# A change to a kernel

A Trainium2 kernel in raw Bass. Each change is traced through the code before it is run; then its result is given, and at the end why.

## The inputs

From the reference program:

~~~python
kernel_name = 'mk_decoder_preln_d2_seqx_r8_778fd9'
~~~

The reference program's inputs, by name, type and shape:

~~~text
x: float32 [128, 64, 128]
ctx_1024: float32 [128, 64, 128]
mask_Bx1xS2_bk0: bool [128, 1, 64]
L0_attn_wq: float32 [128, 128]
L0_attn_bq: float32 [128]
L0_attn_wk: float32 [64, 128]
L0_attn_bk: float32 [64]
L0_attn_wv: float32 [64, 128]
L0_attn_bv: float32 [64]
L0_attn_wo: float32 [128, 128]
L0_attn_bo: float32 [128]
L0_attn_ln_g: float32 [128]
L0_attn_ln_b: float32 [128]
L0_xattn_Wq: float32 [128, 128]
L0_xattn_bq: float32 [128]
L0_xattn_Wk: float32 [128, 128]
L0_xattn_bk: float32 [128]
L0_xattn_Wv: float32 [128, 128]
L0_xattn_bv: float32 [128]
L0_xattn_We: float32 [128, 256]
L0_xattn_be: float32 [128]
L0_ffn_gamma: float32 [128]
L0_ffn_beta: float32 [128]
L0_ffn_w_q: float32 [2048, 128]
L0_ffn_keys: float32 [8, 32, 2, 128]
L0_ffn_key_in: float32 [1024, 128]
L0_ffn_key_out: float32 [1024, 128]
L1_attn_q_w: float32 [128, 128]
L1_attn_q_b: float32 [128]
L1_attn_k_w: float32 [128, 128]
L1_attn_k_b: float32 [128]
L1_attn_v_w: float32 [128, 128]
L1_attn_v_b: float32 [128]
L1_attn_o_w: float32 [128, 128]
L1_attn_o_b: float32 [128]
L1_xattn_W_out: float32 [128, 128]
L1_xattn_scale: float32 []
L1_xattn_log_C: float32 []
L1_ffn_router_w: float32 [128, 8]
L1_ffn_up_w: float32 [8, 128, 512]
L1_ffn_down_w: float32 [8, 512, 128]
~~~

## The kernel

This version passes the check below. Parts that the changes do not touch are left out, as marked.

~~~python
from contextlib import ExitStack
import numpy as np
import concourse.bass as bass
from concourse import mybir
P = 128
SEQ = 64
HEADS = 16
DH = P // HEADS
PAIRS = HEADS // 2
SETS = 2
PER_SET = HEADS // SETS
PARTS = 3
# ... lines 13 to 16 left out
NKEY = 32
BLOCK = 32
PH = 8
TOPK = 8
NEXP = NKEY * NKEY
CHUNKS = NEXP // P
# ... lines 23 to 47 left out
        self.t, self.u, self.pair = t, u, pair
    def now(self, base=0):
        return self.t + (base + 1)
    def before(self, n, base=0):
        return self.t + (base + 1 - n)
# ... lines 53 to 58 left out
def need(eng, sem, value):
    if isinstance(value, int) and value <= 0:
        return
    eng.wait_ge(sem, value)
def tile_col(block, T):
    return block.rearrange("p (t o) -> p t o", o=1)[:, T.t, :]
def staggered(nc, eng, tiles, segments, unrolled=0):
    lag = max(l for l, _ in segments)
    peel = max(lag + 2 + lag % 2, unrolled)
    for s in range(peel):
        for l, seg in segments:
            if s >= l:
                seg(Tile(s - l, (s - l) % 2, (s - l) // 2))
    with nc.Fori(peel // 2, tiles // 2, engines=[eng.engine]) as i:
        for u in range(2):
            for l, seg in segments:
                seg(Tile(2 * i + (u - l), (u - l) % 2, i + (u - l) // 2))
    for s in range(tiles, tiles + lag):
        for l, seg in segments:
            if s - l < tiles:
                seg(Tile(s - l, (s - l) % 2, (s - l) // 2))
def build(nc, x, ctxT, ctx, mask, consts, rows, cols, wq0, wk0, wv0, wo0, xWq, xWk, xWvT, xWeT, wqk, keysT, key_inT,
          key_out, wq1, wk1, wv1, wo1, wout, scal, router, up, down, out):
    NT = x.shape[0] // P
    NG = NT // GROUP
    with ExitStack() as es:
        def sb(name, shape, dt=F32):
            return es.enter_context(nc.sbuf_tensor(name, shape, dt))
        def sem(name):
            return es.enter_context(nc.semaphore(name))
# ... lines 89 to 99 left out
        Mk = sb("Mk", [P, 2 * PH * NKEY])
# ... lines 101 to 128 left out
        ident = C("ident")
        WORK = 19200
        work_space = ExitStack()
        w8 = work_space.enter_context(nc.sbuf_tensor("w8", [P, 2 * NEXP], F32))
# ... lines 133 to 139 left out
        kin = w8[:, 0:NEXP]
        kout = w8[:, 1024:2048].rearrange("p (c d) -> p c d", c=CHUNKS)
        top = [0]
        def carve(n):
            a = top[0]
            top[0] += n
            assert top[0] <= WORK, top[0]
            return work[:, a:a + n]
# ... lines 148 to 170 left out
        rqk = carve(2 * PH * P).rearrange("p (n d) -> p n d", n=2 * PH)
        rkey = carve(2 * PH * NKEY).rearrange("p (n d) -> p n d", n=2 * PH)
# ... lines 173 to 192 left out
        NS = PH * NKEY
        BEST = 2 * PH * TOPK
# ... lines 195 to 198 left out
        DIFF = carve(2 * (BEST + 2 * NS)).rearrange("p (u n) -> p u n", u=2)
        EX = carve(2 * (BEST + 5 * NS)).rearrange("p (u n) -> p u n", u=2)
        V8 = carve(2 * BEST).rearrange("p (u n k) -> p u n k", u=2, k=TOPK)
        CD = carve(PH * PAIRED).rearrange("p (h n) -> p h n", h=PH)
        T8 = carve(2 * PH * TOPK).rearrange("p (u h k) -> p u h k", u=2, k=TOPK)
# ... lines 204 to 218 stand in the diff
        def keys_diff(u):
            return DIFF[:, u, BEST:].rearrange("p (s h k) -> p s h k", s=2, h=PH)
        def keys_of(u):
            return EX[:, u, BEST:BEST + 2 * NS].rearrange("p (s h k) -> p s h k", s=2, h=PH)
        def best_of(u):
            return EX[:, u, 0:BEST].rearrange("p (s h k) -> p s h k", s=2, h=PH)
        def terms_of(u):
            return EX[:, u, BEST + NS:BEST + 5 * NS].rearrange("p (n h k) -> p n h k", n=4, h=PH)
        WIDE_Y, REST, DEEP_X = 1, 2, 3
        FAR = 2.0 ** 100
        NEXT_BELOW = 1.0 - 2.0 ** -24
        chosen_terms = XY[:, 2:6].rearrange("p n h k -> p (n h) k")
# ... lines 231 to 237 stand in the diff
        RING = 2
        SLOTS = 4
        STEPS = 2 * MOE
        AHEAD = 4
# ... lines 242 to 260 left out
        h_up = sb("h_up", [P, RING, 2, WIDE], F32R)
        w_low, d_low = sb("w_low", [P, MOE, HID], F32R), sb("d_low", [P, MOE, HC, P], F32R)
        h_low = sb("h_low", [P, RING, 2, WIDE], F32R)
        assert RING * 2 * WIDE == after_aTg
        sb("routing_work", [P, lg_end - after_aTg])
        a_up, a_low = sb("a_up", [P, 2, WIDE], F32R), sb("a_low", [P, 2, WIDE], F32R)
        gT = sb("gates_turned", [P, 2, WIDE])
        prod, acc, GB = sb("weighted", [P, WIDE]), sb("summed", [P, 2, WIDE]), sb("gates_spread", [P, SLOTS, WIDE])
        assert lg_end + (7 + SLOTS) * WIDE >= attn_end
        w_up, d_up = sb("w_up", [P, MOE, HID], F32R), sb("d_up", [P, MOE, HC, P], F32R)
        assert lg_end + 4 * WIDE + 2 * MOE * HID + (5 + SLOTS) * WIDE <= WORK
        gate_rows = nc.dram_tensor("gate_rows", [NT // QUAD, MOE, WIDE], F32).ap()
        ps = es.enter_context(nc.psum_tensor("ps", [P, 8, 512], F32))
        def bank(b, a, n=P):
            return ps[:, b, a:a + n]
        psS = ps[:, 0:2, :].rearrange("p b (n k) -> p (b n) k", k=SEQ)
        psPT = ps[:, 2:4, :]
        psST = ps[:, 0:2, :]
# ... lines 279 to 285 left out
        psOh = ps[:, 7, 0:PAIRS * 2 * (DH + 1)].rearrange("p (i b d) -> p i b d", i=PAIRS, b=2)
        def group_bank(b, n=P):
            return ps[:, b, 0:GROUP * n].rearrange("p (t d) -> p t d", t=GROUP)
        psE, psVT, psSx, psVx, psAx, psXT, psXO = (group_bank(0), group_bank(1), group_bank(2, SEQ), group_bank(3), group_bank(4),
                                                   group_bank(5), group_bank(6))
        psAg, psYg = [group_bank(4), group_bank(5)], [group_bank(6), group_bank(7)]
        psRg = [group_bank(6, MOE), group_bank(7, MOE)]
        psBN = group_bank(7)
        psTurn, psRoute = group_bank(6), group_bank(6, MOE)
# ... lines 295 to 301 stand in the diff
        psD = [bank(4 + n, 0, WIDE) for n in range(2)]
        gates_of = t64[:, 0:8, :].rearrange("p n t -> p (n t)")[:, 0:2 * QUAD * MOE].rearrange("p (u t n) -> p u t n", u=2, t=QUAD)
        psGT = ps[0:MOE, 7, 0:WIDE]
        psB = bank(7, 0, WIDE).rearrange("p (t d) -> p t d", t=QUAD)
        cTv = cT[:, :].rearrange("p (t b q) -> p t b q", b=2, q=SEQ)
        cTt = cT[:, :].rearrange("p (t d) -> p t d", d=P)
        xTt = xT_all.rearrange("p (t d) -> p t d", d=P)
        cT_quad = cT[:, :].rearrange("p (t d) -> p t d", d=WIDE)
        xs_quad = xs[:, :, :].rearrange("p (s t) d -> p s t d", t=QUAD)
        xs_g, o_g, xT_g, cT_g = by_group(xs), by_group(o_all), by_group(xTt), by_group(cTt)
# ... lines 312 to 322 left out
        phase = sem("phase_ready")
# ... lines 324 to 347 left out
        cand_ready, cand_seen, far_ready, rest_ready, terms_ready = (
            sem("candidates_ready"), sem("candidates_seen"), sem("far_ready"), sem("rest_ready"), sem("terms_ready"))
        rank_seen, keys_turned = sem("rank_seen"), sem("keys_turned")
        less_second, in2_ready, top_ready, hot_ready = (
            sem("less_second"), sem("in_top2_ready"), sem("top_ready"), sem("one_hot_ready"))
# ... lines 353 to 360 stand in the diff
        up_done, hid_ready, h_up_ready, h_split, down_done = (
            sem("up_done"), sem("hidden_ready"), sem("hidden_up_ready"), sem("hidden_split"), sem("down_done"))
        gb_in = [sem(f"gates_spread{n}_in") for n in range(SLOTS)]
        prod_ready, acc_done, back_done, out_ready = sem("prod_ready"), sem("acc_done"), sem("back_done"), sem("out_ready")
        PHASE = dict(attn0=1, norm0=2, out0=3, cross0=4, memory=5, attn1=6, cross1=7, routing=8, experts=9)
# ... lines 366 to 374 left out
        def _(sp):
# ... lines 376 to 390 left out
            for n in range(X_PARTS):
                part = slice(n * NT // X_PARTS, (n + 1) * NT // X_PARTS)
                sp.dma_start(xs[:, part, :], xv[:, part, :]).then_inc(x_in[n], 16)
            for dst, src in loads:
                sp.dma_start(dst, src).then_inc(loaded, 16)
            sp.dma_start(cT[:, :], ctxT).then_inc(ctx_loaded, 16)
            sp.wait_ge(phase, PHASE["norm0"])
            sp.dma_start(kin, key_inT).then_inc(tables, 16)
# ... lines 399 to 404 stand in the diff
            sp.wait_ge(phase, PHASE["cross1"])
            ctx_v, ctxT_v = ctx.rearrange("(t p) d -> t p d", p=P), ctxT.rearrange("p (t c) -> t p c", c=P)
            def ctx_load(T):
                need(sp, vb_ready, T.before(2, ATTN["cross1"]))
                sp.dma_start(ctile[:, T.u, :], ctx_v[T.t]).then_inc(ctx_in[T.u], 16)
            def keys_load(T):
                need(sp, sT_done, T.before(2))
                sp.dma_start(ctx_keys[:, T.u, :], ctxT_v[T.t]).then_inc(keys_in[T.u], 16)
            staggered(nc, sp, NT, [(0, ctx_load), (0, keys_load)])
            ov = out.rearrange("(t p) d -> p t d", p=P)
            def keep_gate_rows(T):
                sp.wait_ge(gT_ready, T.now())
                sp.dma_start(gate_rows[T.t], gT[0:MOE, T.u, :]).then_inc(rows_out, 16)
            def spread_gates(T):
                sp.wait_ge(rows_out, T.step(16, 16))
                for e in range(MOE):
                    need(sp, prod_ready, T.step(MOE, e + 1 - SLOTS))
                    sp.dma_start(GB[:, e % SLOTS, :], gate_rows[T.t, e].unsqueeze(0).to_broadcast([P, WIDE])).then_inc(gb_in[e % SLOTS], 16)
            def store(T):
                sp.wait_ge(out_ready, T.now())
                sp.dma_start(ov.rearrange("p (s t) d -> p s t d", t=QUAD)[:, T.t], xs_quad[:, T.t]).then_inc(stored, 16)
            staggered(nc, sp, NT // QUAD, [(0, keep_gate_rows), (0, spread_gates), (2, store)])
            sp.wait_ge(stored, 16 * (NT // QUAD))
        @block.gpsimd
        def _(pool):
# ... lines 430 to 437 left out
            pool.tensor_tensor(part_rows, ident[:, 0:PARTS], ident[:, SEQ:SEQ + PARTS], ALU.add)
            pool.tensor_copy(bias_parts[:, 0], R("bv0")).then_inc(bias_step, 1)
            pool.wait_ge(bias_step, 1)
            pool.tensor_tensor(bias_rest[:, 0], R("bv0"), bias_parts[:, 0], ALU.subtract).then_inc(bias_step, 1)
# ... lines 442 to 444 left out
            pool.tensor_tensor(bias_rest[:, 1], bias_rest[:, 0], bias_parts[:, 1], ALU.subtract).then_inc(bias_step, 1)
# ... lines 446 to 451 left out
            pool.tensor_tensor(bias_rest[:, 0], bias_rest[:, 0], bias_rest[:, 2], ALU.add).then_inc(bias_step, 1)
            pool.wait_ge(bias_step, 6)
            pool.tensor_tensor(bias_b[:, :], bias_b[:, :], bias_rest[:, 0], ALU.add).then_inc(bias_ready, 1)
# ... lines 455 to 464 left out
            def add_output_bias(T):
                pool.wait_ge(xn_ready, T.now(NORM["attn0"]))
                pool.tensor_tensor(xs[:, T.t, :], xs[:, T.t, :], R("bo0"), ALU.add).then_inc(x_biased, 1)
            pool.wait_ge(phase, PHASE["attn0"])
            staggered(nc, pool, NT, [(0, spread(ATTN["attn0"])), (0, add_output_bias)])
# ... lines 470 to 472 left out
            def moments(T):
# ... lines 474 to 481 left out
                pool.tensor_tensor(total, st[:, :, 1], st[:, :, 4], ALU.add)
                pool.tensor_tensor(apart, st[:, :, 1], st[:, :, 4], ALU.subtract)
                pool.tensor_tensor(square, st[:, :, 2], st[:, :, 5], ALU.add).then_inc(moment_step, 1)
# ... lines 485 to 487 left out
                pool.tensor_scalar(square, square, 1.0 / P, EPS, ALU.mult, ALU.add).then_inc(moment_step, 1)
# ... lines 489 to 491 left out
                pool.tensor_tensor(square, square, apart, ALU.add).then_inc(moment_step, 1)
# ... lines 493 to 499 left out
            staggered(nc, pool, NG, [(0, moments)])
            pool.wait_ge(phase, PHASE["memory"])
            def candidates(T):
# ... lines 503 to 506 left out
                pool.tensor_tensor(CD[:, :, 0:TOP2 * TOPK].rearrange("p h (i j) -> p h i j", i=TOP2),
                                   x[:, :, 0:TOP2].unsqueeze(3).to_broadcast([P, PH, TOP2, TOPK]),
                                   y.unsqueeze(2).to_broadcast([P, PH, TOP2, TOPK]), ALU.mult)
                pool.tensor_tensor(CD[:, :, TOP2 * TOPK:].rearrange("p h (i j) -> p h i j", i=DEEP),
                                   x[:, :, TOP2:].unsqueeze(3).to_broadcast([P, PH, DEEP, TOP2]),
                                   y[:, :, 0:TOP2].unsqueeze(2).to_broadcast([P, PH, DEEP, TOP2]), ALU.mult).then_inc(cand_ready, 1)
            def terms(T):
                u = T.u
# ... lines 515 to 530 stand in the diff
                pool.tensor_tensor(deep, rest, second[:, 1], ALU.mult).then_inc(terms_ready, 1)
# ... lines 532 to 539 stand in the diff
            def ctx_values(T):
                u = T.u
                pool.wait_ge(ctx_in[u], T.pair * 16 + 16)
                need(pool, pv_done, T.before(2, ATTN["cross1"]))
                need(pool, w_split, T.before(LATER + 1))
# ... lines 545 to 557 left out
            def lower_weights(T):
# ... lines 559 to 562 left out
                pool.tensor_tensor(w_low_parts[:, T.t], up_parts[:, T.t], w_up_parts[:, T.t], ALU.subtract)
                pool.tensor_tensor(d_low_parts[:, T.t], down_parts[:, T.t], d_up_parts[:, T.t], ALU.subtract).then_inc(w_split, 1)
            staggered(nc, pool, NT, [(0, ctx_values), (LATER, lower_weights)])
        @block.scalar
        def _(act):
            act.wait_ge(loaded, 16 * N_LOADS)
            act.activation(sc[:, 2:3], sc[:, 1:2], ACT.Exp).then_inc(bound_ready, 1)
            act.activation(maskq_b[:, :], C("mask_q"), ACT.Copy)
            act.activation(maskk_b[:, :, :].rearrange("p g c -> p (g c)"), C("mask_k"), ACT.Copy).then_inc(masks_ready, 1)
            act.wait_ge(folds_done, 1)
            act.activation(small[:, A1, :], bank(0, 0), ACT.Copy)
            act.activation(small[:, A2, :], bank(0, P), ACT.Copy)
            act.activation(sc[:, 30:31], bank(5, 0, 1), ACT.Copy)
            act.activation(Mk[:, :], ps[:, 1, :], ACT.Copy).then_inc(folds_ready, 1)
# ... lines 577 to 579 left out
            def copy_aT(base, projected, projected_base):
                def seg(T):
                    act.wait_ge(aT_raw, T.now(base))
                    need(act, projected, T.before(2, projected_base))
                    act.activation(aT[:, T.u, :], psA, ACT.Copy).then_inc(aT_ready, 1)
# ... lines 585 to 590 left out
            def copy_probsT(base, half):
                def seg(T):
# ... lines 593 to 595 left out
                    act.activation(PT[:, T.u, half * 512:half * 512 + 512], psPT[:, half, :], ACT.Copy).then_inc(turned_ready, 1)
# ... lines 597 to 611 left out
            def copy_v(base):
                def seg(T):
                    act.wait_ge(v_done, T.now(base))
                    need(act, pv_done, T.before(2, base))
                    for h in range(2):
                        part = slice(SEQ * h, SEQ * h + SEQ)
                        ins = act.activation(VBp[part, T.u, :, :, h, 0:DH], psV[part, :].rearrange("p (b i d) -> p b i d", b=2, i=PAIRS), ACT.Copy)
# ... lines 619 to 628 left out
            def copy_oT(base):
                def seg(T):
                    act.wait_ge(oT_done, T.now(base))
                    need(act, y_done, T.before(2, PROJ["cross1"]))
                    act.activation(OT[:, T.u, :], psOT, ACT.Copy).then_inc(oT_ready, 1)
# ... lines 634 to 636 left out
            act.wait_ge(phase, PHASE["attn0"])
            b0 = ATTN["attn0"]
            staggered(nc, act, NT, [(6, copy_probsT(b0, 1)), (5, exps(b0)), (2, copy_aT(NORM["attn0"], v_done, b0)), (0, scaled_rows),
# ... lines 640 to 647 left out
            staggered(nc, act, NG, [(0, squares)])
# ... lines 649 to 653 left out
            staggered(nc, act, NG, [(1, copy_ints)])
            deviations(5)
            act.wait_ge(phase, PHASE["cross0"])
            def copy_xnT(T):
                act.wait_ge(aT_raw, T.now(NORM["cross0"]))
                need(act, e_done, T.before(2))
                act.activation(aTg[:, T.u], psAx, ACT.Copy).then_inc(aT_ready, 1)
# ... lines 661 to 668 left out
            def x_exps(T):
# ... lines 670 to 672 left out
                act.activation(Vt[:, u], psVx, ACT.Copy).then_inc(v_ready, 1)
# ... lines 674 to 680 left out
            def copy_pT(T):
                act.wait_ge(pT_raw, T.now())
                need(act, xo_done, T.before(2))
                act.activation(PBT[:, T.u], psXT, ACT.Copy).then_inc(pT_ready, 1)
# ... lines 685 to 691 left out
            def keep_xT(T):
                act.wait_ge(bn_raw, T.now())
                act.activation(xT_g[:, T.t], psBN, ACT.Copy).then_inc(bn_ready, 1)
            staggered(nc, act, NG, [(1, copy_xnT), (3, copy_pT), (2, x_exps), (1, entangle), (6, keep_xT), (5, normed_rows)])
# ... lines 696 to 698 left out
            act.activation(KI.rearrange("p (j i) -> p i j", j=NKEY), kin.rearrange("p (i j) -> p i j", j=NKEY), ACT.Copy).then_inc(keys_turned, 1)
            deviations(6, 1)
            act.wait_ge(phase, PHASE["memory"])
            def normed(T):
                need(act, sim_done, T.before(2))
                act.activation(xb[:, T.u, :], xTt[:, T.t, :], ACT.Identity, scale=sc[:, 13:14], bias=sc[:, 14:15])\
                    .then_inc(xb_ready, 1)
            def key_exps(T):
# ... lines 707 to 709 left out
                act.activation(EX[:, T.u, 0:BEST + 2 * NS], DIFF[:, T.u], ACT.Exp).then_inc(ex_ready, 1)
            def exps_before_gelu(T):
                if T.u == 1:
                    key_exps(T)
            def exps_after_gelu(T):
                if T.u == 0:
                    key_exps(T)
            def best_one_hot(T):
                act.wait_ge(d_ready, T.now())
                need(act, scaled_ready, T.before(2))
                act.activation(hots[:, :, T.u], keys_diff(T.u), ACT.Relu, scale=FAR, bias=1.0).then_inc(top_ready, 1)
            def scaled_one_hots(T):
                u = T.u
                act.wait_ge(hot_ready, T.now())
                act.wait_ge(rz_ready, T.now())
                need(act, sides_ready, T.before(1))
                for h in range(PH):
                    ins = act.activation(one_hot_sides[:, :, :, h, :], one_hots_of(u)[:, :, :, h, :], ACT.Copy, scale=RZ[:, u, h:h + 1])
                ins.then_inc(scaled_ready, 1)
            def above_floor(T):
                u = T.u
                act.wait_ge(floor_ready, T.now())
                act.wait_ge(terms_ready, T.now())
                need(act, xy_ready, T.before(1))
                for h in range(PH):
# ... lines 735 to 744 stand in the diff
            b1 = ATTN["attn1"]
            staggered(nc, act, NT, [(3, copy_probsT(b1, 1)), (0, copy_aT(NORM["attn1"], v_done, b1)), (5, turned_output), (2, exps(b1)),
                                    (0, copy_k("attn1")), (0, copy_q("attn1")), (1, copy_v(b1)), (2, copy_probsT(b1, 0))])
            deviations(8)
            act.wait_ge(experts_in, 32)
            for e in range(0, MOE, 2):
                act.activation(w_up[:, e:e + 2].rearrange("p e h -> p (e h)"), up_w[:, e:e + 2].rearrange("p e h -> p (e h)"), ACT.Copy)
            for e in range(0, MOE, 2):
                ins = act.activation(d_up[:, e:e + 2].rearrange("p e c d -> p (e c d)"),
                                     down_w[:, e:e + 2].rearrange("p e c d -> p (e c d)"), ACT.Copy)
            ins.then_inc(w_step, 1)
            act.wait_ge(phase, PHASE["cross1"])
# ... lines 757 to 765 left out
            staggered(nc, act, NT, [(2, tanhs), (4, copy_oT(OUTT["cross1"])), (2, bounded_exps)])
            deviations(9)
            act.wait_ge(phase, PHASE["routing"])
            def keep_aT(g, bank):
                act.wait_ge(aT_raw, NORM["routing"] + g + 1)
                act.activation(cT_g[:, g], bank, ACT.Copy).then_inc(aT_ready, 1)
# ... lines 772 to 782 left out
            def upper_half(T, k):
# ... lines 784 to 786 left out
                act.activation(h_up[:, n], hid[n], ACT.Copy).then_inc(h_up_ready, 1)
# ... lines 788 to 798 left out
            staggered(nc, act, NT // QUAD, [(0, of(gelu, 0)), (0, of(upper_half, 0)), (0, between)], unrolled=BESIDE + 1)
        @block.tensor
        def _(pe):
# ... lines 802 to 806 left out
            for n in range(2 * PH):
# ... lines 808 to 812 left out
            def transposed(base, banks):
                def seg(T):
                    pe.wait_ge(xn_ready, T.now(base))
                    need(pe, aT_ready, T.before(len(banks), base))
                    for t in range(GROUP):
                        ins = pe.transpose(banks[T.u % len(banks)][:, t, :], xng[:, T.u, t, :], ident)
                    ins.then_inc(aT_raw, 1)
                return seg
            def transposed_beside_q(name, nbase):
                base = ATTN[name]
                def seg(T):
# ... lines 824 to 827 left out
                    pe.transpose(psA, xn[:, T.u, :], ident).then_inc(aT_raw, 1)
# ... lines 829 to 884 left out
            def scoresT(base):
                def seg(T):
                    u = T.u
                    pe.wait_ge(keys_in[u], T.pair * 16 + 16)
# ... lines 889 to 935 left out
            def outputT(base, nbase):
                def seg(T):
                    pe.wait_ge(o_ready, T.now(base))
                    if base == ATTN["cross1"]:
                        need(pe, oT_ready, T.before(1, OUTT["cross1"]))
                        pe.sem_inc(pe_seen, 1)
                        for b in range(2):
                            for h in range(2):
                                side = slice(SEQ * h, SEQ * h + SEQ)
                                ins = pe.matmul(psOT[side, SEQ * b:SEQ * b + SEQ], O[side, T.u, 0, SEQ * b:SEQ * b + SEQ], ident[side, side],
                                                start=True, stop=True)
                    else:
                        need(pe, oT_ready, T.before(1, OUTT["attn1"]))
                        pe.wait_ge(kc_ready, T.ahead(4, base, NT))
                        ins = pe.transpose(psOT1, O[:, T.u, 0], ident)
# ... lines 951 to 963 left out
            pe.wait_ge(phase, PHASE["attn0"])
            pe.wait_ge(bias_ready, 1)
            n0 = NORM["attn0"]
            staggered(nc, pe, NT, [(0, transposed_beside_q("attn0", n0)), (2, project_v("attn0", n0, small[:, WV0, :], bias_b)),
                                   (1, project_q("attn0", n0, wq0_s)), (4, values_of_pairs(b0)), (3, probsT(b0, 0)),
                                   (0, project_k("attn0", n0, wk0_s)), (3, probsT(b0, 1)), (1, scores(b0, False))])
            pe.wait_ge(phase, PHASE["out0"])
# ... lines 971 to 976 left out
            staggered(nc, pe, NG, [(1, transposed(NORM["out0"], psAg)), (2, project_ints)])
            pe.wait_ge(phase, PHASE["cross0"])
# ... lines 979 to 986 left out
            def x_scores(T):
# ... lines 988 to 997 left out
                for t in range(GROUP):
                    ins = pe.transpose(psVx[:, t, :], VT[:, u, t, :], ident)
                ins.then_inc(v_raw, 1)
            def x_probsT(T):
                pe.wait_ge(p_ready, T.now())
                need(pe, pT_ready, T.before(1))
                for t in range(GROUP):
                    ins = pe.transpose(psXT[:, t, :], PB[:, T.u, t, :], ident)
# ... lines 1006 to 1013 left out
            def turn_rows_bn(T):
                pe.wait_ge(bn_xn, T.now())
                need(pe, bn_ready, T.before(1))
                for t in range(GROUP):
                    ins = pe.transpose(psBN[:, t, :], yg[:, T.u, t, :], ident)
                ins.then_inc(bn_raw, 1)
            staggered(nc, pe, NG, [(2, x_scores), (1, transposed(NORM["cross0"], [psAx])), (6, turn_rows_bn), (3, x_probsT), (1, entangled),
                                   (3, x_values)])
            pe.wait_ge(phase, PHASE["memory"])
            pe.wait_ge(tables, 16 * (1 + P // NKEY))
            pe.wait_ge(keys_turned, 1)
            def key_scores(T):
                pe.wait_ge(xb_ready, T.now())
                need(pe, d_ready, T.before(1))
                need(pe, back_ready, T.before(5))
# ... lines 1029 to 1036 stand in the diff
                pe.wait_ge(sides_ready, T.now())
                need(pe, back_ready, T.before(1))
                pe.sem_inc(pe_seen, 1)
                for n in range(BLOCK):
                    for g in range(P // BLOCK):
# ... lines 1042 to 1060 stand in the diff
            staggered(nc, pe, NT, [
                (7, out_project(oT_ready, OUTT["attn1"], PROJ["attn1"], lambda u: OT[:, u, :], small[:, WO1, :], (vb_ready, 4, b1))),
                (4, values_of_pairs(b1)), (2, project_v("attn1", n1, small[:, WV1, :], None)), (3, probsT(b1, 0)), (5, outputT(b1, n1)),
                (0, transposed_beside_q("attn1", n1)), (3, probsT(b1, 1)), (1, scores(b1, True)), (0, project_k("attn1", n1, wk1_s[:, :])),
                (0, project_q("attn1", n1, wq1_s[:, :]))])
            b2 = ATTN["cross1"]
            pe.wait_ge(phase, PHASE["cross1"])
            n2 = NORM["cross1"]
            def place_q(T):
                pe.wait_ge(xn_ready, T.now(n2))
                need(pe, aT_ready, T.before(1, n2))
                pe.transpose(psXQ, xn[:, T.u, :], ident).then_inc(aT_raw, 1)
            staggered(nc, pe, NT, [
                (5, out_project(oT_ready, OUTT["cross1"], PROJ["cross1"], lambda u: OT[:, u, :], small[:, WOUT, :])), (3, values_of_heads(b2)),
                (0, place_q), (1, scoresT(b2)), (3, outputT(b2, n2))])
            pe.wait_ge(phase, PHASE["routing"])
            def turn_rows(g, bank):
                pe.wait_ge(xn_ready, NORM["routing"] + g + 1)
                for t in range(GROUP):
                    ins = pe.transpose(bank[:, t, :], cT_g[:, g, t, :], ident)
# ... lines 1081 to 1117 left out
            def turn_gates(T):
# ... lines 1119 to 1121 left out
                for t in range(QUAD):
                    ins = pe.transpose(psGT[:, t * P:t * P + P], gates_of[:, T.u, t, :], ident)
# ... lines 1124 to 1136 left out
            def back(T):
# ... lines 1138 to 1140 left out
                for t in range(QUAD):
                    ins = pe.transpose(psB[:, t, :], acc[:, T.u, t * P:t * P + P], ident)
# ... lines 1143 to 1162 left out
            staggered(nc, pe, NT // QUAD, [(1, ups(0)), (2, downs(STEPS - 2)), (1, ups(1)), (2, downs(STEPS - 1)), (1, turn_first), (0, turn_later),
                                           (1, between(2, 10)), (2, back), (1, between(10, STEPS))])
        @block.vector
        def _(dve):
            seen = [0]
            def rsqrt(dst, src, width=NT):
                seen[0] += 1
                dve.tensor_scalar(t64[:, 0, 0:width], src, EPS, None, ALU.add).then_inc(var_ready, 1)
# ... lines 1171 to 1276 left out
            dve.sem_inc(phase, 1)
            def quantised_rows(T):
# ... lines 1279 to 1281 left out
                dve.tensor_scalar(xn[:, u, :], xn[:, u, :], MAGIC, -MAGIC, ALU.add, ALU.add).then_inc(xn_step, 1)
# ... lines 1283 to 1314 left out
            def less_maxima(base, g):
                def seg(T):
# ... lines 1317 to 1319 left out
                    dve.tensor_tensor(set_of(PQ, T.u, g), psS[:, heads, :],
                                      mx[:, T.u, heads].unsqueeze(2).to_broadcast([P, PER_SET, SEQ]), ALU.subtract).then_inc(less_max, 1)
# ... lines 1322 to 1342 left out
            def add_output(T):
                dve.wait_ge(y_done, T.now(PROJ["cross1"]))
                dve.tensor_tensor(xs[:, T.t, :], psXY, xs[:, T.t, :], ALU.add).then_inc(y_used, 1)
            def biased_output(T):
                need(dve, res_ready, T.before(2))
                dve.wait_ge(y_done, T.now(PROJ["attn1"]))
                dve.tensor_tensor(ytmp[:, T.u, :], psY, R("bo1"), ALU.add).then_inc(y_used, 1)
            def add_biased(T):
                dve.wait_ge(y_used, T.now(PROJ["attn1"]))
                dve.tensor_tensor(xs[:, T.t, :], xs[:, T.t, :], ytmp[:, T.u, :], ALU.add).then_inc(res_ready, 1)
# ... lines 1353 to 1365 left out
            dve.sem_inc(phase, 1)
# ... lines 1367 to 1388 left out
            dve.sem_inc(phase, 1)
            quant_g, back_g = group_cols(s_in[:, 0, :]), group_cols(s_in[:, 1, :])
            def quantised_output(T):
                u = T.u
                need(dve, aT_raw, T.before(2, NORM["out0"]))
                for t in range(GROUP):
                    ins = dve.tensor_scalar(xng[:, u, t, :], o_g[:, T.t, t, :], quant_g[:, T.t, t:t + 1], MAGIC, ALU.mult, ALU.add)
                ins.then_inc(xn_ready, 1)
            def scaled_projection(T):
                dve.wait_ge(y_done, T.now(PROJ["out0"]))
                for t in range(GROUP):
                    ins = dve.scalar_tensor_tensor(out=xs_g[:, T.t, t, :], in0=psYg[T.u][:, t, :], scalar=back_g[:, T.t, t:t + 1],
                                                   in1=xs_g[:, T.t, t, :], op0=ALU.mult, op1=ALU.add)
# ... lines 1402 to 1408 left out
            staggered(nc, dve, NG, [(0, quantised_output), (2, scaled_projection), (3, stats_of_added)])
# ... lines 1410 to 1413 left out
            dve.sem_inc(phase, 1)
            def x_maxima(T):
# ... lines 1416 to 1420 left out
                dve.tensor_tensor(SX[:, u], psSx, xden[:, 0, u, :].unsqueeze(2).to_broadcast([P, GROUP, SEQ]), ALU.subtract)\
                    .then_inc(nmx_ready, 1)
            def x_sums(T):
                u = T.u
                dve.wait_ge(p_ready, T.now())
                dve.tensor_reduce(xden[:, 1, u, :], PB[:, u], X, ALU.add).then_inc(rden_ready, 1)
                dve.wait_ge(rden_ready, T.now())
                dve.reciprocal(xden[:, 2, u, :], xden[:, 1, u, :]).then_inc(xrec_ready, 1)
            def add_cross(T):
# ... lines 1430 to 1432 left out
                for t in range(GROUP):
                    ins = dve.scalar_tensor_tensor(out=xs_g[:, T.t, t, :], in0=psXO[:, t, :], scalar=xden[:, 2, u, t:t + 1],
                                                   in1=xs_g[:, T.t, t, :], op0=ALU.mult, op1=ALU.add)
# ... lines 1436 to 1444 left out
            staggered(nc, dve, NG, [(2, x_maxima), (7, feature_stats), (3, x_sums), (4, add_cross), (0, normed_groups(NORM["cross0"]))])
# ... lines 1446 to 1453 left out
            dve.tensor_tensor(sc[:, 14:15], K("beta"), sc[:, 29:30], ALU.subtract)
            dve.drain()
            dve.sem_inc(phase, 1)
            sim = psSim.rearrange("p (n k) -> p n k", k=NKEY)
            def top_keys(T):
# ... lines 1459 to 1461 left out
                for n in range(2 * PH):
                    ins = dve.max(V8[:, T.u, n, :], sim[:, n, :])
                ins.then_inc(v8_ready, 1)
            def less_best(T):
# ... lines 1466 to 1469 left out
                dve.tensor_tensor(keys_diff(u), sim.rearrange("p (s h) k -> p s h k", s=2), top.to_broadcast([P, 2, PH, NKEY]),
                                  ALU.subtract).then_inc(d_ready, 1)
            def best_less(T):
# ... lines 1473 to 1476 left out
                dve.tensor_tensor(best_diff(u), best, best[:, :, :, 0:1].to_broadcast([P, 2, PH, TOPK]), ALU.subtract)\
                    .then_inc(best_less_ready, 1)
            def top_pairs(T):
# ... lines 1480 to 1482 left out
                for h in range(PH):
                    ins = dve.max(T8[:, T.u, h, :], CD[:, h, :])
                ins.then_inc(t8_ready, 1)
            def pair_floors(T):
# ... lines 1487 to 1489 left out
            def pair_sums(T):
                need(dve, rz_ready, T.before(2))
                dve.wait_ge(t8_ready, T.now())
                dve.tensor_reduce(Z[:, T.u, :], T8[:, T.u], X, ALU.add).then_inc(z_ready, 1)
            def pair_shares(T):
                need(dve, scaled_ready, T.before(2))
                dve.wait_ge(z_ready, T.now())
                dve.reciprocal(RZ[:, T.u, :], Z[:, T.u, :]).then_inc(rz_ready, 1)
            def chosen(T):
# ... lines 1499 to 1503 left out
            def turn_sides(T):
                dve.wait_ge(xy_ready, T.now())
                dve.wait_ge(scaled_ready, T.now())
                need(dve, spread_done, T.before(2))
                dve.transpose(XT[:, T.u], x_side)
# ... lines 1509 to 1521 stand in the diff
            def stats_with_memory(T):
# ... lines 1523 to 1530 stand in the diff
            bias_columns("bq1", "bk1")
            dve.drain()
            dve.sem_inc(phase, 1)
            b1 = ATTN["attn1"]
            staggered(nc, dve, NT, [(0, normed_beside_spread(NORM["attn1"])), (5, head_sums(b1)), (8, add_biased), (5, normalised(b1, OUTT["attn1"])),
# ... lines 1536 to 1541 left out
            dve.sem_inc(phase, 1)
# ... lines 1543 to 1562 left out
            staggered(nc, dve, NT, [(0, normed_rows(NORM["cross1"])), (1, spread_queries), (5, add_output), (5, stats_of_sum), (3, normalised_heads)])
            row_moments()
            rsqrt(rs[:, :], var)
            dve.sem_inc(phase, 1)
            def normed_in_place(g):
                for t in range(GROUP):
                    ins = dve.tensor_scalar(cT_g[:, g, t, :], xs_g[:, g, t, :], mean_g[:, g, t:t + 1], rs_g[:, g, t:t + 1],
                                            ALU.subtract, ALU.mult)
# ... lines 1571 to 1577 left out
            def less_largest(tiles):
                n = tiles.stop - tiles.start
                dve.drain()
                dve.tensor_tensor(le[:, tiles], lg[:, tiles], l8[:, tiles, 0:1].to_broadcast([P, n, MOE]), ALU.subtract).then_inc(lg_less_max, 1)
                dve.tensor_tensor(lw[:, tiles], lg[:, tiles], l8[:, tiles, MOE_K - 1:MOE_K].to_broadcast([P, n, MOE]), ALU.is_ge)
            def shares(n, tiles):
# ... lines 1584 to 1588 left out
                dve.tensor_reduce(lz[:, 0, tiles], lw[:, tiles], X, ALU.add)
# ... lines 1590 to 1594 left out
            def halves(T):
# ... lines 1596 to 1600 left out
                dve.tensor_tensor(a_low[:, u, :], cT_quad[:, T.t, :], a_up[:, u, :].bitcast(F32), ALU.subtract).then_inc(a_split, 1)
# ... lines 1602 to 1631 left out
            def lower_half(T, k):
# ... lines 1633 to 1635 left out
                dve.tensor_tensor(h_low[:, n], hid[n], h_up[:, n].bitcast(F32), ALU.subtract).then_inc(h_split, 1)
            def added(T, e):
# ... lines 1638 to 1641 left out
                else:
                    dve.tensor_tensor(acc[:, T.u, :], acc[:, T.u, :], prod[:, :], ALU.add).then_inc(acc_done, 1)
# ... lines 1644 to 1661 left out
            def add_experts(T):
                dve.wait_ge(back_done, T.now())
                dve.tensor_tensor(xs_quad[:, T.t], xs_quad[:, T.t], psB, ALU.add).then_inc(out_ready, 1)
# ... lines 1665 to 1740 left out
~~~

## The check

Each version is built for the chip and then run in the instruction-level simulator with its race detector on. The run must end, and the outputs must be finite and agree with the reference within bounds. A version can fail by a data race, a semaphore race, a deadlock, NaN or inf, wrong values, a read of memory that it has not written, or a refusal by the build. The simulator fills memory that was never written with NaN and refuses most reads of bytes that still belong to an earlier tile.

## Change 1, to the kernel above

~~~diff
--- before.py
+++ after.py
@@ -204,15 +204,16 @@
         Z = carve(2 * PH).rearrange("p (u h) -> p u h", u=2)
         FLOOR = carve(2 * PH).rearrange("p (u h) -> p u h", u=2)
         RZ = carve(2 * PH).rearrange("p (u h) -> p u h", u=2)
-        hots = carve(3 * 2 * NS).rearrange("p (r s h k) -> p s r h k", r=3, s=2, h=PH)
-        IN2 = hots[:, :, 2]
+        hots = carve(4 * 2 * NS).rearrange("p (r s h k) -> p s r h k", r=4, s=2, h=PH)
+        IN2 = [hots[:, :, 2 + u] for u in range(2)]
         KI = carve(NEXP)
         sides = carve(8 * NS)
         XY = sides.rearrange("p (k n h) -> p n h k", n=8, h=PH)
         XT = carve(2 * NEXP).rearrange("p (u k t) -> p u k t", u=2, k=NKEY)
         YT = carve(2 * NEXP).rearrange("p (u k t) -> p u k t", u=2, k=NKEY)
         WT = carve(NEXP)
-        HT = carve(2 * NEXP).rearrange("p (u c d) -> p u c d", u=2, c=CHUNKS)
+        HT = carve(2 * NEXP).rearrange("p (u n) -> p u n", u=2)
+        XH = carve(2 * P).rearrange("p (u d) -> p u d", u=2)
         HG = w8[:, 0:NEXP].rearrange("p (c d) -> p c d", c=CHUNKS)
         def best_diff(u):
             return DIFF[:, u, 0:BEST].rearrange("p (s h k) -> p s h k", s=2, h=PH)
@@ -231,7 +232,7 @@
         one_hot_sides = sides.rearrange("p (k a r h) -> p a r h k", a=4, r=2, h=PH)[:, 0:4:3]
         x_side, y_side = [sides.rearrange("p (k a n) -> p k a n", k=NKEY, a=4)[:, :, a:4:2] for a in range(2)]
         def one_hots_of(u):
-            return hots[:, :, u:3:2 - u]
+            return hots[:, :, u:4:2]
         HC = HID // P
         QUAD = 4
         WIDE = QUAD * P
@@ -295,7 +296,7 @@
         psW = ps[:, 0:2, :].rearrange("p q (k t) -> p q k t", k=NKEY)
         psABOVE = ps[:, 2:4, :].rearrange("p q (n h k) -> p (q n) h k", n=2, h=PH)
         psG = ps[:, 4:6, :].rearrange("p b (c d) -> p (b c) d", d=P)
-        psH = ps[:, 6:8, :].rearrange("p b (c d) -> p (b c) d", d=P)
+        psH = ps[:, 6:8, :]
         psM = bank(4, 0)
         psSim = ps[:, 0, :]
         psU = [ps[:, 2 * n:2 * n + 2, :] for n in range(RING)]
@@ -353,8 +354,9 @@
         scaled_ready, best_less_ready = sem("scaled_one_hots_ready"), sem("best_less_ready")
         share_ready, xy_ready, sides_ready, spread_done, back_ready, back_turned = (
             sem("share_ready"), sem("xy_ready"), sem("sides_ready"), sem("spread_done"), sem("back_ready"), sem("back_turned"))
-        h_done, h_ready, hg_ready, m_done = sem("h_done"), sem("h_ready"), sem("hg_ready"), sem("m_done")
+        h_done, h_ready, gated_ready, hg_ready, m_done = sem("h_done"), sem("h_ready"), sem("gated_ready"), sem("hg_ready"), sem("m_done")
         y_used_x, y_used_m = sem("xout_used"), sem("memory_used")
+        raw_in = [sem("raw_tile0_in"), sem("raw_tile1_in")]
         lg_done, lg_ready, lg_less_max, le_ready = sem("lg_done"), sem("lg_ready"), sem("lg_less_max"), sem("le_ready")
         a_step, a_split, w_step, w_split = sem("a_step"), sem("a_split"), sem("w_step"), sem("w_split")
         g_turned, gT_ready, g_ready, rows_out = sem("gates_turned_done"), sem("gates_turned_ready"), sem("gates_taken"), sem("gate_rows_out")
@@ -399,6 +401,11 @@
             for j in range(P // NKEY):
                 sp.dma_start(kout[NKEY * j:NKEY * j + NKEY], key_out.rearrange("(a c j) d -> j a c d", a=NKEY, c=CHUNKS)[j])\
                     .then_inc(tables, 16)
+            sp.wait_ge(phase, PHASE["memory"])
+            def raw_tile(T):
+                need(sp, h_done, T.before(2))
+                sp.dma_start(XH[:, T.u, :], xTt[:, T.t, :]).then_inc(raw_in[T.u], 16)
+            staggered(nc, sp, NT, [(0, raw_tile)])
             sp.wait_ge(phase, PHASE["attn1"])
             sp.dma_start(up_w, up.rearrange("e p h -> p e h")).then_inc(experts_in, 16)
             sp.dma_start(down_w, down.rearrange("e (c p) d -> p e c d", p=P)).then_inc(experts_in, 16)
@@ -515,16 +522,15 @@
                 x, y = keys_of(u)[:, 0], keys_of(u)[:, 1]
                 second = best_of(u)[:, :, :, 1:2].to_broadcast([P, 2, PH, NKEY])
                 rest, deep, wide = [terms_of(u)[:, n] for n in (REST, DEEP_X, WIDE_Y)]
-                need(pool, hot_ready, T.before(1))
-                need(pool, scaled_ready, T.before(1))
-                pool.tensor_tensor(IN2, keys_of(u), second, ALU.subtract).then_inc(less_second, 1)
+                need(pool, scaled_ready, T.before(2))
+                pool.tensor_tensor(IN2[u], keys_of(u), second, ALU.subtract).then_inc(less_second, 1)
                 pool.tensor_tensor(wide, y, second[:, 0], ALU.mult)
                 pool.wait_ge(less_second, T.now())
                 pool.sem_inc(rank_seen, 1)
-                pool.tensor_scalar(IN2, IN2, 0.0, None, ALU.is_ge).then_inc(in2_ready, 1)
+                pool.tensor_scalar(IN2[u], IN2[u], 0.0, None, ALU.is_ge).then_inc(in2_ready, 1)
                 pool.wait_ge(in2_ready, T.now())
                 pool.sem_inc(rank_seen, 1)
-                pool.tensor_scalar(rest, IN2[:, 0], -1.0, 1.0, ALU.mult, ALU.add).then_inc(far_ready, 1)
+                pool.tensor_scalar(rest, IN2[u][:, 0], -1.0, 1.0, ALU.mult, ALU.add).then_inc(far_ready, 1)
                 pool.wait_ge(far_ready, T.now())
                 pool.tensor_tensor(rest, rest, x, ALU.mult).then_inc(rest_ready, 1)
                 pool.wait_ge(rest_ready, T.now())
@@ -532,8 +538,13 @@
             def second_one_hot(T):
                 pool.wait_ge(far_ready, T.now())
                 pool.wait_ge(top_ready, T.now())
-                pool.tensor_tensor(IN2, IN2, hots[:, :, T.u], ALU.subtract).then_inc(hot_ready, 1)
-            staggered(nc, pool, NT, [(0, candidates), (1, second_one_hot), (0, terms)])
+                pool.tensor_tensor(IN2[T.u], IN2[T.u], hots[:, :, T.u], ALU.subtract).then_inc(hot_ready, 1)
+            def gated(T):
+                u = T.u
+                pool.wait_ge(h_ready, T.now())
+                pool.wait_ge(back_ready, T.now())
+                pool.tensor_tensor(HT[:, u], WT, HT[:, u], ALU.mult).then_inc(gated_ready, 1)
+            staggered(nc, pool, NT, [(0, candidates), (3, gated), (1, second_one_hot), (0, terms)])
             pool.wait_ge(phase, PHASE["attn1"])
             staggered(nc, pool, NT, [(0, spread(ATTN["attn1"]))])
             pool.wait_ge(phase, PHASE["cross1"])
@@ -735,10 +746,14 @@
                     ins = act.activation(psABOVE[:, :, h, :], terms_of(u)[:, :, h, :], ACT.Relu, scale=FAR, bias=FLOOR[:, u, h:h + 1])
                 ins.then_inc(share_ready, 1)
             def hidden(T):
-                need(act, hg_ready, T.before(2))
+                need(act, back_turned, T.before(2))
                 act.wait_ge(h_done, T.now())
-                act.activation(HT[:, T.u], psH, ACT.Gelu).then_inc(h_ready, 1)
-            staggered(nc, act, NT, [(0, normed), (2, exps_before_gelu), (5, hidden), (2, exps_after_gelu), (2, best_one_hot), (3, above_floor),
+                act.activation(HT[:, T.u].rearrange("p (b n) -> p b n", b=2), psH, ACT.Gelu).then_inc(h_ready, 1)
+            def copy_gated(T):
+                act.wait_ge(back_turned, T.now())
+                need(act, m_done, T.before(1))
+                act.activation(HG, psG, ACT.Copy).then_inc(hg_ready, 1)
+            staggered(nc, act, NT, [(0, normed), (6, copy_gated), (2, exps_before_gelu), (5, hidden), (2, exps_after_gelu), (2, best_one_hot), (3, above_floor),
                                     (3, scaled_one_hots)])
             deviations(7)
             act.wait_ge(phase, PHASE["attn1"])
@@ -1029,8 +1044,9 @@
                 pe.matmul(psSim, xb[:, T.u, :], Mk[:, :], start=True, stop=True).then_inc(sim_done, 1)
             def hidden(T):
                 need(pe, h_ready, T.before(1))
-                for c in range(CHUNKS):
-                    ins = pe.matmul(psH[:, c, :], KI[:, c * P:c * P + P], xTt[:, T.t, :], start=True, stop=True)
+                pe.wait_ge(raw_in[T.u], T.pair * 16 + 16)
+                for b in range(2):
+                    ins = pe.matmul(psH[:, b, :], XH[:, T.u, :], KI[:, b * WIDE:b * WIDE + WIDE], start=True, stop=True)
                 ins.then_inc(h_done, 1)
             def spread_heads(T):
                 pe.wait_ge(d_ready, T.ahead(4, 0, NT))
@@ -1042,19 +1058,19 @@
                         rows = slice(BLOCK * g, BLOCK * g + BLOCK)
                         ins = pe.matmul(psW[rows, n // 16, :, n % 16], XT[rows, T.u, :, n], YT[rows, T.u, :, n], start=True, stop=True)
                 ins.then_inc(spread_done, 1)
-            def turn_weights(T):
-                pe.wait_ge(back_ready, T.now())
+            def turn_gated(T):
+                pe.wait_ge(gated_ready, T.now())
                 need(pe, hg_ready, T.before(1))
                 need(pe, y_used_m, T.before(1))
                 for c in range(CHUNKS):
-                    ins = pe.transpose(psG[:, c, :], WT[:, c * P:c * P + P], ident)
+                    ins = pe.transpose(psG[:, c, :], HT[:, T.u, c * P:c * P + P], ident)
                 ins.then_inc(back_turned, 1)
             def mixed(T):
                 pe.wait_ge(hg_ready, T.now())
                 for c in range(CHUNKS):
                     ins = pe.matmul(psM, HG[:, c, :], kout[:, c, :], start=c == 0, stop=c == CHUNKS - 1)
                 ins.then_inc(m_done, 1)
-            staggered(nc, pe, NT, [(6, mixed), (0, key_scores), (4, hidden), (5, turn_weights), (4, spread_heads)])
+            staggered(nc, pe, NT, [(7, mixed), (0, key_scores), (4, hidden), (6, turn_gated), (4, spread_heads)])
             b1 = ATTN["attn1"]
             pe.wait_ge(phase, PHASE["attn1"])
             n1 = NORM["attn1"]
@@ -1509,13 +1525,8 @@
                 dve.transpose(YT[:, T.u], y_side).then_inc(sides_ready, 1)
             def turn_back(T):
                 dve.wait_ge(spread_done, T.now())
-                need(dve, back_turned, T.before(1))
+                need(dve, gated_ready, T.before(1))
                 dve.transpose(WT, psW.rearrange("p q k t -> p k q t")).then_inc(back_ready, 1)
-            def gated(T):
-                dve.wait_ge(h_ready, T.now())
-                dve.wait_ge(back_turned, T.now())
-                need(dve, m_done, T.before(1))
-                dve.tensor_tensor(HG, psG, HT[:, T.u], ALU.mult).then_inc(hg_ready, 1)
             def add_memory(T):
                 dve.wait_ge(m_done, T.now())
                 dve.tensor_tensor(xs[:, T.t, :], psM, xs[:, T.t, :], ALU.add).then_inc(y_used_m, 1)
@@ -1523,8 +1534,8 @@
                 dve.wait_ge(y_used_m, T.now())
                 dve.sem_inc(x_seen, 1)
                 dve.bn_stats(st_all[:, T.t, :], xs[:, T.t, :])
-            staggered(nc, dve, NT, [(2, top_pairs), (0, top_keys), (2, pair_floors), (2, pair_sums), (7, stats_with_memory), (0, less_best), (3, chosen), (5, gated),
-                                    (3, turn_sides), (4, turn_back), (5, add_memory), (2, pair_shares), (0, best_less)])
+            staggered(nc, dve, NT, [(2, top_pairs), (0, top_keys), (2, pair_floors), (2, pair_sums), (8, stats_with_memory), (0, less_best), (3, chosen),
+                                    (3, turn_sides), (4, turn_back), (6, add_memory), (2, pair_shares), (0, best_less)])
             row_moments()
             rsqrt(rs[:, :], var)
             blank_values("vones_pairs")
~~~

### Trace

1. Hunks in order.
- `hots` goes from 3 to 4 rows, `IN2` becomes a list by parity, `HT` becomes flat `[P, 2, 1024]`, and `XH` `[P, 2, 128]` is new.
- `one_hots_of` slices `u:4:2`.
- `psH` becomes the plain view of banks 6 and 7.
- Semaphores `gated_ready` and `raw_in[2]` are new.
- SP gains the `raw_tile` loop.
- Pool `terms` and `second_one_hot` use `IN2[u]`, and Pool gains `gated` at lag 3.
- ACT `hidden` changes its wait to `back_turned`, and ACT gains `copy_gated` at lag 6.
- PE `hidden` swaps operands and waits on `raw_in`. `turn_weights` at lag 5 becomes `turn_gated` at lag 6, and `mixed` moves to lag 7.
- DVE `turn_back` waits on `gated_ready`, and DVE `gated` is removed. `add_memory` moves to lag 6 and `stats_with_memory` to lag 8.

2. Space. Growth is 2·NS = 512 words for `hots` plus 256 for `XH`, so 768 words or 3072 bytes. The earlier carves and any reset of `top` are in left-out lines, so the total against `WORK` cannot be formed.

3. One-hot rows. Does the new slice pick the right pair? For u=0, `0:4:2` gives rows 0 and 2; for u=1, `1:4:2` gives rows 1 and 3. `IN2[u]` is row 2+u, and the top one-hot is row u. Reuse of `IN2[u]` by tile t waits for `scaled_ready` ≥ t-1, so tile t-2 has been scaled; that scaling itself waited on `hot_ready` of t-2. The rows are consistent.

4. `XH`. SP writes slot u for tile t after `h_done` ≥ t-1, which covers tile t-2. PE waits `raw_in[T.u]` ≥ pair·16+16: 16 for tiles 0 and 1, 32 for tiles 2 and 3, and so on. Each slot has its own semaphore, and its next DMA starts only after the previous full count was consumed, so no partial completions mix. The Trainium skill's DMA page says only the full 16 means that all data landed, and this wait asks for the full multiple. Bytes are written before PE reads them.

5. Operand shapes. `hidden` now computes `XH.T @ KI` into [token, 512] per bank, for two banks. 512 fp32 are 2 KiB, the limit of one bank. `KI` columns keep the order that `WT` columns had in the old chunked product, so `WT * HT` pairs the same experts. Pool `gated` reads `WT` and `HT`, both carved from SBUF, and no PSUM. `copy_gated` reads banks 4 and 5 from ACT, which is legal.

6. Slots of `HT`. ACT `hidden` on tile t waits `back_turned` ≥ t-1, so PE has finished reading tile t-2 from that slot. Pool rewrites in place after `h_ready`, and PE turns it after `gated_ready`. The data chain is ordered; what remains is whether the queues can all advance.

7. Queue orders at loop step s, from the segment lists (within a step `staggered` emits in list order):
- PE: `mixed(s-7)`, `key_scores(s)`, `hidden(s-4)`, `turn_gated(s-6)`, `spread_heads(s-4)`.
- ACT: `normed(s)`, `copy_gated(s-6)`, odd `key_exps(s-2)`, `hidden(s-5)`, and the rest.
- Pool: `candidates(s)`, `gated(s-3)`, `second_one_hot(s-1)`, `terms(s)`.

8. First trips by hand. At PE step 4, `hidden(0)` has no `h_ready` wait. At ACT step 5, `copy_gated` is not yet active since 5 < 6; `hidden(0)` waits `h_done` ≥ 1 and raises `h_ready` to 1. At PE step 5, `hidden(1)` waits `need(pe, h_ready, T.before(1))`: t+0 = 1, which can be met. `turn_gated` is inactive until step 6. So far the queues can pass.

9. Does step 6 close? On ACT, `copy_gated(0)` is emitted before `hidden(1)`. Its line `act.wait_ge(back_turned, T.now())` needs `back_turned` ≥ 1. The only increment of `back_turned` is in PE `turn_gated`, whose first call is `turn_gated(0)` at PE step 6.

10. On PE in step 6, `hidden(2)` is emitted before `turn_gated(0)`. Its `need(pe, h_ready, T.before(1))` gives 2+1-1 = 2, a positive int, so PE issues `wait_ge(h_ready, 2)`. `h_ready` is raised only by ACT `hidden`, and its second increment is `hidden(1)`, at ACT step 6 and behind `copy_gated(0)`.

11. The ring therefore reads: ACT `copy_gated(0)` waits on PE `turn_gated(0)`; PE holds that behind `hidden(2)`; `hidden(2)` waits on ACT `hidden(1)`; ACT holds that behind `copy_gated(0)`. Could queue reordering rescue it? The Trainium skill's TensorE page lets only LDWEIGHTS be pulled ahead while matmuls stay in program order, and calls ACT strict FIFO. A wait therefore blocks what follows it. No other increment of `h_ready` or `back_turned` appears in the printed text or in the diff.

12. Is it an artefact of peeling? PE peels 7+2+1 = 10 steps and ACT peels 6+2 = 8, so step 6 is unrolled on both with the same order. A middle trip s=20 has the same ring: ACT `copy_gated(14)` before `hidden(15)`, and PE `hidden(16)` needing `h_ready` ≥ 16 before `turn_gated(14)`. The old text avoided it because ACT had no wait on `back_turned`; the gating was on DVE.

13. Pool and DVE, briefly. `gated(0)` needs `h_ready` ≥ 1 and `back_ready` ≥ 1. Both come from step 5 or earlier of ACT and from the DVE spread path, so even with `gated_ready` granted the ring of step 11 stands alone. `psG` reuse (`hg_ready`) and `HG` reuse (`m_done` before 1) are guarded.

14. Weighing: slots, layouts and DMA counts hold, and the unformed space total gives no printed evidence of refusal. The ACT/PE ring at step 6 does not depend on timing and stops every schedule. The forecast is a hang early in the memory phase.

Verdict before the run: it deadlocks (chance of passing: 3 in 100).

### Result

The version deadlocked.

~~~text
DeadlockException: Deadlock detected!
simulate(): machine quiescent with 7 timeline(s) still parked — deadlock:
  Core 0: ACT waits for PE, PE waits for ACT.
  The program has branches, so an instruction said to be still to come may never run.
  Core 0: ACT is stuck at I-2082 (Activation, kernel.py:755): back_turned (Sem216) is 0 and must be >= 1. PE I-4900 (Matmult, kernel.py:1066) would add 1, but comes 10 instructions after I-4889, where PE is stuck; 11 more instructions would add to it.
  Core 0: PE is stuck at I-4889 (EventSemaphore, just before kernel.py:1049): h_ready (Sem218) is 1 and must be >= 2. ACT I-2084 (Activation, kernel.py:751) would add 1, but comes 1 instruction after I-2082, where ACT is stuck; 8 more instructions would add to it.
  Core 0: PL is stuck at I-807 (EventSemaphore, just before kernel.py:514): ex_ready (Sem193) is 4 and must be >= 5. ACT I-2088 (Activation, kernel.py:721) would add 1, but comes 4 instructions after I-2082, where ACT is stuck; 5 more instructions would add to it.
  Core 0: DVE is stuck at I-11805 (EventSemaphore, just before kernel.py:1500): candidates_ready (Sem198) is 4 and must be >= 5. PL I-809 (TensorTensor, kernel.py:517) would add 1, but comes 2 instructions after I-807, where PL is stuck; 3 more instructions would add to it.
  Core 0: SP is stuck at I-14088 (FusedRegOps, just before kernel.py:407): h_done (Sem217) is 2 and must be >= 3. PE I-4891 (Matmult, kernel.py:1049) would add 1, but comes 2 instructions after I-4889, where PE is stuck; 9 more instructions would add to it.
~~~

## Why change 1 failed

Another version passed the same check. Against the failing version:

~~~diff
--- before.py
+++ after.py
@@ -753,7 +753,7 @@
                 act.wait_ge(back_turned, T.now())
                 need(act, m_done, T.before(1))
                 act.activation(HG, psG, ACT.Copy).then_inc(hg_ready, 1)
-            staggered(nc, act, NT, [(0, normed), (6, copy_gated), (2, exps_before_gelu), (5, hidden), (2, exps_after_gelu), (2, best_one_hot), (3, above_floor),
+            staggered(nc, act, NT, [(0, normed), (2, exps_before_gelu), (5, hidden), (2, exps_after_gelu), (2, best_one_hot), (6, copy_gated), (3, above_floor),
                                     (3, scaled_one_hots)])
             deviations(7)
             act.wait_ge(phase, PHASE["attn1"])
@@ -1070,7 +1070,7 @@
                 for c in range(CHUNKS):
                     ins = pe.matmul(psM, HG[:, c, :], kout[:, c, :], start=c == 0, stop=c == CHUNKS - 1)
                 ins.then_inc(m_done, 1)
-            staggered(nc, pe, NT, [(7, mixed), (0, key_scores), (4, hidden), (6, turn_gated), (4, spread_heads)])
+            staggered(nc, pe, NT, [(7, mixed), (0, key_scores), (6, turn_gated), (4, hidden), (4, spread_heads)])
             b1 = ATTN["attn1"]
             pe.wait_ge(phase, PHASE["attn1"])
             n1 = NORM["attn1"]
~~~

The simulator reports "ACT waits for PE, PE waits for ACT". At step 6 ACT's list runs `(6, copy_gated)` before `(5, hidden)`, so `copy_gated(0)` parks on `act.wait_ge(back_turned, T.now())`, with 0 against 1. Only PE `turn_gated(0)` raises it, and PE's list puts `(4, hidden)` before `(6, turn_gated)`. PE `hidden(2)` needs `h_ready` ≥ 2+1-1 = 2; the value is 1, because the second increment is ACT `hidden(1)`, behind the parked copy. Pool (`ex_ready` 4 of 5), DVE and SP are held downstream.

In the kernel before the change, PE `hidden` had the same `h_ready` wait, but the psG consumer was DVE `gated`, so ACT did not wait for `back_turned` and `hidden(1)` could run.

The repair moves `copy_gated` after ACT `hidden`, and `turn_gated` before PE `hidden`. `gated_ready` for tile 0 needs only `h_ready` 1 and `back_ready` 1, so either move cuts this printed ring; each alone is not run. No wait is removed, so it is a cure.

The rule comes from the code and message: two waits on two in-order engines, each ahead of the increment that the other wait needs, close a ring. A chip would hang too: the debugging page lists an unsatisfiable set of semaphore waits as a cause of hangs.

The trace in hindsight. Steps 9 to 11 decided it, and their numbers match the message: `back_turned` 0 of 1 and `h_ready` 1 of 2. Recounting gives peels of 10 for PE and 8 for ACT, and the s=20 ring of tiles 14, 15 and 16 holds. Step 13 is consistent with Pool being parked at the following `candidates(4)`, past `gated(0)`. Step 2 rested on left-out carves; the build got through to simulation and the passing version leaves those carves alone, so the space doubt is settled. The handling of `HT`, `XH` and the one-hot rows in steps 3 to 6 stands unchanged in the version that passed.

To carry over. When work moves to another in-order engine and brings a new wait, expand one software-pipeline step of both engines' segment lists. Check that the two waits do not both stand ahead of the increment that the other wait needs.
